# A change to a kernel

A Trainium2 kernel in raw Bass. Each change is traced through the code before it is run; then its result is given, and at the end why.

## The inputs

From the reference program:

~~~python
kernel_name = 'mk_xattn_ffn_d2_seqx_r8_b64c0d'
~~~

The reference program's inputs, by name, type and shape:

~~~text
x: float32 [16, 128, 256]
fside_S2_0: float32 [128]
ctx_2048: float32 [16, 128, 256]
L0_xattn_k: float32 [16, 256]
L0_ffn_W: float32 [256, 256]
L0_ffn_bias: float32 [256]
L0_ffn_rw1: float32 [64, 256]
L0_ffn_rb1: float32 [64]
L0_ffn_rw2: float32 [32, 64]
L0_ffn_rb2: float32 [32]
L0_ffn_A: float32 [16, 16, 256]
L0_ffn_B: float32 [16, 256, 16]
L0_ffn_gates: float32 [16]
L1_xattn_wq: float32 [256, 256]
L1_xattn_bq: float32 [256]
L1_xattn_wkv: float32 [512, 256]
L1_xattn_bkv: float32 [512]
L1_xattn_wp: float32 [256, 256]
L1_xattn_bp: float32 [256]
L1_ffn_router_w: float32 [32, 256]
L1_ffn_expert_bias: float32 [32]
L1_ffn_gate_w: float32 [32, 128, 256]
L1_ffn_up_w: float32 [32, 128, 256]
L1_ffn_down_w: float32 [32, 256, 128]
L1_ffn_shared_gate_w: float32 [128, 256]
L1_ffn_shared_up_w: float32 [128, 256]
L1_ffn_shared_down_w: float32 [256, 128]
~~~

## The kernel

This version passes the check below. Parts that the changes do not touch are left out, as marked.

~~~python
from contextlib import ExitStack
import numpy as np
import concourse.bass as bass
from concourse import mybir
# ... lines 5 to 26 stand in the diff
    ROFF[_n] = (_o, _w)
    _o += _w
NROWS = _o
class Engine:
    def __init__(self, sem):
        self.sem, self.count, self.queue, self.seen = sem, 0, [], {}
    def _waits(self, waits):
        for w in waits:
            if w is None:
                continue
            if isinstance(w, list):
                self._waits(w)
                continue
            sem, val = w
            if self.seen.get(id(sem), 0) < val:
                self.seen[id(sem)] = val
                self.queue.append(lambda e, s=sem, v=val: e.wait_ge(s, v))
    def __call__(self, fn, *waits, inc=True):
        self._waits(waits)
# ... lines 46 to 49 left out
        self.queue.append(lambda e: fn(e).then_inc(self.sem, 1))
        return (self.sem, self.count)
    def dma(self, sem, out, in_, *waits):
        self._waits(waits)
        sem[1] += 16
        self.queue.append(lambda e: e.dma_start(out, in_).then_inc(sem[0], 16))
        return (sem[0], sem[1])
# ... lines 57 to 59 left out
class Ring:
    def __init__(self, slots, last=()):
        self.slots = slots
        self.free = [(i, list(last)) for i in range(len(slots))]
    def take(self):
        i, w = self.free.pop(0)
        return i, self.slots[i], w
    def get(self):
        while not self.free:
            yield
# ... lines 70 to 76 stand in the diff
            return ctx.enter_context(nc.sbuf_tensor(name, shape, dt))
        def sem(name):
            return ctx.enter_context(nc.semaphore(name))
        def dsem(name):
            return [sem(name), 0]
        def ring(name, shape, n, dt=F32):
# ... lines 83 to 89 stand in the diff
        def P(name):
            o, w = OFF[name]
            return pk[:, o:o + w]
        def R(name):
            o, w = ROFF[name]
            return rows[:, o:o + w]
# ... lines 96 to 101 stand in the diff
        xv = a_x.rearrange("b d l -> d b l")
        t_x, t_cT = [None] * 4, [None] * 4
        def load_group(g):
            s = slice(GB * g, GB * g + GB)
            t_x[g] = SP.dma(d_x[g], xs[:, s, :], xv[:, s, :])
# ... lines 107 to 109 left out
        t_pk = SP.dma(d_pk, pk[:, :], a_pack)
# ... lines 111 to 116 left out
        half = sb("half", [128, NE])
# ... lines 118 to 123 left out
        c_h = PO(lambda e: e.memset(half[:, :], 0.5))
# ... lines 125 to 131 left out
        c_lgb = DVE(lambda e: e.tensor_tensor(lgb[:, :], R("rb2"), R("gates"), ALU.add), t_rows)
        small = ring("small", [128, 16], 8)
        def norm(b, src_ready, out_ring):
# ... lines 135 to 145 left out
            t = DVE(lambda e: e.tensor_scalar(o[:, :], xs[:, b, :], mv[:, 0:1], rstd, ALU.subtract, ALU.mult), t, w)
            small.done(si, t)
            return i, o, t
        def transposed(src, t_src):
            pi, p, w = yield from psum.get()
            for c in range(2):
# ... lines 152 to 158 stand in the diff
        wtb = big[:, 1, 1536:1792].bitcast(BF16)
        wsm = sb("wsm", [128, 8])
        wdg = big[:, 1, 1792:2048].rearrange("p (c n) -> p c n", c=2)
        t_wint = []
        t_qp = SP.dma(dsem("d_qp"), big[:, 1, 0:1024], a_qp)
        last = None
        for n in range(2):
            wv = big[:, 1, 512 * n:512 * n + 512].rearrange("p (c i) -> p c i", c=2)
# ... lines 167 to 195 left out
        T = {}
        jobs = []
        def spawn(job):
            jobs.append(job)
        def need(*key):
            while key not in T:
                yield
        def run_jobs():
            while jobs:
                for job in list(jobs):
                    try:
                        next(job)
# ... lines 208 to 221 stand in the diff
            xn_r.done(i, tp)
            vi, vT, wv = yield from vT_r.get()
            yield
            te = AC(lambda e: e.activation(vT[:, :], p[:, 0:256], ACT.Copy), tp, wv)
            psum.done(pi, te)
            T["vT", b] = (vi, vT, te)
        def A2(g, hh, b0):
            if b0 == 0:
                T["kv", g, hh] = yield from kv_r.get()
            ki, kv, wk = T["kv", g, hh]
            for b in (GB * g + b0, GB * g + b0 + 1):
                vi, vT, te = T["vT", b]
# ... lines 234 to 293 left out
        def A4(b):
            g = b // GB
            ai, AT, _ = T["AT", g]
            ui, u, tu = T["u", b]
            t = PO(lambda e: e.tensor_tensor(u[:, :, :], u[:, :, :], AT[:, :, b % GB, :], ALU.add), tu, T["ATt", g])
            if b % GB == GB - 1:
                AT_r.done(ai, t)
            pi, p, tp = yield from transposed(u[:, :, :].rearrange("p c d -> p (c d)"), t)
            u_r.done(ui, tp)
            yield
# ... lines 304 to 315 stand in the diff
            xn_r.done(i, tp)
            vi, xT, wv = yield from xT_r.get()
            yield
            te = AC(lambda e: e.activation(xT[:, :], p[:, 0:256], ACT.Copy), tp, wv)
            psum.done(pi, te)
# ... lines 321 to 323 left out
        def B2(b):
            vi, xT, te = T["xT", b]
# ... lines 326 to 362 left out
            t = DVE(lambda e: e.tensor_scalar(c2, R("iota")[:, 0:16], ixf[:, 0:1], s[:, 0:1], ALU.is_equal, ALU.mult),
                    t, ti)
            t2 = DVE(lambda e: e.tensor_scalar(co, R("iota")[:, 0:16], ixf[:, 1:2], s[:, 1:2], ALU.is_equal, ALU.mult))
# ... lines 366 to 389 left out
        def B4(b):
# ... lines 391 to 393 left out
            for c in range(2):
                PE(lambda e, c=c: e.matmul(p[:, 0:256], xT[:, 128 * c:128 * c + 128],
                                           P("W")[:, 256 * c:256 * c + 256], start=(c == 0), stop=False),
                   w, te, inc=False)
            for c in range(2):
                t = PE(lambda e, c=c: e.matmul(p[:, 0:256], wxT[:, 128 * c:128 * c + 128],
                                               P("B")[:, 256 * c:256 * c + 256], start=False, stop=(c == 1)),
                       tw, inc=(c == 1))
            xT_r.done(vi, t)
            wxT_r.done(wj, t)
            yield
# ... lines 405 to 421 stand in the diff
            t = DVE(lambda e: e.reciprocal(sc[:, 2:3], sc[:, 1:2]), t)
            i, xi, w = yield from xi_r.get()
            t0 = DVE(lambda e: e.tensor_scalar(xi[:, :], src[:, :], sc[:, 2:3], MAGIC, ALU.mult, ALU.add), t, w)
            j, xib, w = yield from xib_r.get()
            t = DVE(lambda e: e.tensor_scalar(xib[:, :], xi[:, :], -MAGIC, None, ALU.add), t0, w)
# ... lines 427 to 430 left out
            for c in range(2):
                t = PE(lambda e, c=c: e.transpose(pb[:, 128 * c:128 * c + 128], xib[:, 128 * c:128 * c + 128], idb[:, :]),
                       t, w, c_idb, inc=(c == 1)) or t
# ... lines 434 to 470 left out
            t = DVE(lambda e: e.tensor_tensor(v[:, :], p2[:, 0:256], R("bv"), ALU.add), t, wv, t_rows)
# ... lines 472 to 488 left out
            t = PO(lambda e: e.tensor_tensor(q[:, :], q[:, :], R("bq"), ALU.add), t)
# ... lines 490 to 562 left out
        def C3(b):
            i, o, t = T["o", b]
            si, sm = T["sm", b]
            k, xiT, t, t0 = yield from quantized(o, t, sm)
            o_r.done(i, t0)
            pi, p, t = yield from int_product(k, xiT, t, 1)
            wi, wt, w = yield from w_r.get()
            yield
            t = DVE(lambda e: e.scalar_tensor_tensor(out=wt[:, :], in0=p[:, 0:256], scalar=sm[:, 1:2], in1=swb[:, 1, :],
                                                     op0=ALU.mult, op1=ALU.mult), t, w)
            psum.done(pi, t)
            sm_r.done(si, t)
            t = DVE(lambda e: e.tensor_tensor(xs[:, b, :], xs[:, b, :], wt[:, :], ALU.add), t, T["xc", b])
            w_r.done(wi, t)
# ... lines 577 to 613 stand in the diff
            yield
            tl = AC(lambda e: e.activation(C_, B_, ACT.Ln), t)
            yield
            t = DVE(lambda e: e.tensor_scalar(B_, B_, -1.0, None, ALU.add), tl)
# ... lines 618 to 718 stand in the diff
        def products():
            for g in range(NB // GB):
                for hh in range(2):
                    for b0 in (0, 2):
                        yield from need("vT", GB * g + b0 + 1)
                        yield from A2(g, hh, b0)
                        yield
        def skips():
# ... lines 727 to 729 left out
        def conv():
            for g in range(NB // GB):
                for hp in range(8):
                    yield from need("kvt", g, hp // 4)
                    for co in range(2):
                        yield from A3(g, hp, co)
                        for _ in range(PACE if g else 0):
                            yield
                T["ATdone", g] = True
# ... lines 739 to 751 stand in the diff
                    yield from f(b)
# ... lines 753 to 791 stand in the diff
        block.gpsimd(PO.run)
        block.vector(DVE.run)
        block.tensor(PE.run)
def kernel(**inputs):
# ... lines 796 to 801 left out
    pack = np.zeros((128, NPACK), f)
    def put(name, m):
        o, w = OFF[name]
        pack[:m.shape[0], o:o + w] = m
    pid = np.arange(128)
# ... lines 807 to 812 left out
    put("rw1", halves(I["L0_ffn_rw1"].T))
    put("rw2", I["L0_ffn_rw2"][:16].T)
    put("W", halves(I["L0_ffn_W"].T))
    put("A", halves(I["L0_ffn_A"].reshape(256, 256).T))
    put("B", halves(I["L0_ffn_B"].transpose(0, 2, 1).reshape(256, 256)))
# ... lines 818 to 827 stand in the diff
    cx = I["ctx_2048"]
    ctxT = np.ascontiguousarray(cx.reshape(16, 128, 2, 128).transpose(3, 2, 0, 1))
    def up(g):
        return g.transpose(0, 2, 1).reshape(-1, 2, 128, 128).transpose(0, 2, 1, 3)
# ... lines 832 to 841 stand in the diff
    build(nc, *args)
    r = run_bass_kernel_spmd(nc, [arrays], core_ids=[0])
    return r.results[0]["out_0"]
~~~

## The check

Each version is built for the chip and then run in the instruction-level simulator with its race detector on. The run must end, and the outputs must be finite and agree with the reference within bounds. A version can fail by a data race, a semaphore race, a deadlock, NaN or inf, wrong values, a read of memory that it has not written, or a refusal by the build. The simulator fills memory that was never written with NaN and refuses most reads of bytes that still belong to an earlier tile.

## Change 1, to the kernel above

~~~diff
--- before.py
+++ after.py
@@ -5,22 +5,27 @@
 F32 = mybir.dt.float32
 BF16 = mybir.dt.bfloat16
 U32 = mybir.dt.uint32
+I32 = mybir.dt.int32
 ALU = mybir.AluOpType
 ACT = mybir.ActivationFunctionType
 AX = mybir.AxisListType
 NB = 16
 NE = 32
+KT = 4
+NT = 95
 GB = 4
 MAGIC = 12582912.0
+WORK = 8300
 PACK = [("ident", 128), ("par", 2), ("cols", 4), ("rw1", 128), ("rw2", 16),
-        ("W", 512), ("A", 512), ("B", 512), ("wk", 512), ("wv", 512), ("rw", 64)]
+        ("W", 512), ("A", 512), ("B", 512), ("wk", 512), ("wv", 512), ("rw", 64),
+        ("before", 128), ("sel", 128), ("low", 128), ("tok", 16), ("code", 8)]
 OFF = {}
 _o = 0
 for _n, _w in PACK:
     OFF[_n] = (_o, _w)
     _o += _w
 NPACK = _o
-ROWS = [("skip", 128), ("bias", 256), ("rb2", 16), ("gates", 16), ("bq", 256), ("bv", 256), ("bp", 256), ("eb", 32), ("iota", 32)]
+ROWS = [("skip", 128), ("bias", 256), ("rb2", 16), ("gates", 16), ("bq", 256), ("bv", 256), ("bp", 256), ("eb", 32), ("iota", 96), ("key", 32)]
 ROFF = {}
 _o = 0
 for _n, _w in ROWS:
@@ -70,7 +75,7 @@
         return self.take()
     def done(self, i, *toks):
         self.free.append((i, list(toks)))
-def build(nc, a_x, a_ctxT, a_tk, a_pack, a_qp, a_rows, a_gu, a_wd, out):
+def build(nc, a_x, a_ctxT, a_tk, a_pack, a_qp, a_rows, a_w, out):
     ctx = ExitStack()
     with ctx:
         def sb(name, shape, dt=F32):
@@ -83,7 +88,6 @@
             return Ring([sb(f"{name}{i}", shape, dt) for i in range(n)])
         PE, DVE, AC, PO, SP = (Engine(sem(n)) for n in ("s_pe", "s_dve", "s_act", "s_pool", "s_sp"))
         xs = sb("xs", [128, NB, 256])
-        cT = sb("cT", [128, 2, NB, 128])
         tk = sb("tk", [128, 16, 256])
         pk = sb("pk", [128, NPACK])
         rows = sb("rows", [128, NROWS])
@@ -96,6 +100,38 @@
         ident = P("ident")
         psum = Ring([ctx.enter_context(nc.psum_tensor(f"ps{i}", [128, 512], F32)) for i in range(6)])
         psO = Ring([ctx.enter_context(nc.psum_tensor(f"po{i}", [128, 512], F32)) for i in range(2)])
+        arena = sb("arena", [128, NE * 768])
+        work = sb("work", [128, WORK])
+        def cutter(base, off=0):
+            at = [off]
+            def carve(shape, dt=F32):
+                n = int(np.prod(shape[1:])) // (2 if dt == BF16 else 1)
+                v = base[0:shape[0], at[0]:at[0] + n]
+                at[0] += n
+                assert at[0] <= base.shape[1], at[0]
+                if dt == BF16:
+                    v = v.bitcast(BF16)
+                if len(shape) == 3:
+                    v = v.rearrange("p (a b) -> p a b", a=shape[1])
+                if len(shape) == 4:
+                    v = v.rearrange("p (a b c) -> p a b c", a=shape[1], b=shape[2])
+                return v
+            def ring_of(shape, n, dt=F32, last=()):
+                return Ring([carve(shape, dt) for _ in range(n)], last)
+            return carve, ring_of
+        carve, aring = cutter(arena)
+        big = carve([128, 2, 4096])
+        z_r = aring([128, 512], 3)
+        AT_r = aring([128, 2, GB, 128], 2)
+        vT_r = aring([128, 256], 9)
+        u_r = aring([128, 2, 128], 6)
+        cT = carve([128, 2, NB, 128])
+        xT_r = aring([128, 256], 4)
+        hb_r = aring([64, 3, 128], 3)
+        wx_r = aring([128, 256], 3)
+        kz_r = aring([128, 2, 2, 128], 3)
+        _, wring = cutter(work)
+        wxT_r = wring([128, 256], 3)
         d_pk, d_rows, d_tk = dsem("d_pk"), dsem("d_rows"), dsem("d_tk")
         d_x = [dsem(f"d_x{g}") for g in range(4)]
         d_cT = [dsem(f"d_cT{g}") for g in range(4)]
@@ -152,7 +188,6 @@
                 t = PE(lambda e, c=c: e.transpose(p[:, 128 * c:128 * c + 128], src[:, 128 * c:128 * c + 128], ident),
                        t_src, w, t_pk, inc=(c == 1))
             return pi, p, t
-        big = sb("big", [128, 2, 4096])
         wint = sb("wint", [128, 2, 2, 256], BF16)
         swb = sb("swb", [128, 2, 256])
         wtmp = big[:, 1, 1024:1536]
@@ -208,14 +243,10 @@
                     except StopIteration:
                         jobs.remove(job)
         xn_r = ring("xn", [128, 256], 3)
-        vT_r = ring("vT", [128, 256], 9)
         kv_r = Ring([big[:, i, :].rearrange("p (c b n) -> p c b n", c=2, b=GB) for i in range(2)])
         kv_r.free[1] = (1, t_wint[0] + t_wint[1])
-        z_r = ring("z", [128, 512], 3)
-        AT_r = ring("AT", [128, 2, GB, 128], 2)
-        u_r = ring("u", [128, 2, 128], 6)
         s_r = ring("s", [128, 2, 16], 2)
-        w_r = ring("w", [128, 256], 2)
+        w_r = wring([128, 256], 2)
         def A1(b):
             i, xn, t = yield from norm(b, t_x[b // GB], xn_r)
             pi, p, tp = yield from transposed(xn, t)
@@ -304,12 +335,8 @@
             t = DVE(lambda e: e.tensor_tensor(xs[:, b, :], p[:, 0:256], xs[:, b, :], ALU.add), tp)
             psum.done(pi, t)
             T["xA", b] = t
-        xT_r = ring("xT", [128, 256], 4)
-        hb_r = ring("hb", [64, 3, 128], 3)
         lg_r = ring("lg", [128, 80], 4)
         ix_r = ring("ix", [128, 8], 3, U32)
-        wx_r = ring("wx", [128, 256], 3)
-        wxT_r = ring("wxT", [128, 256], 3)
         def B1(b):
             i, xn, t = yield from norm(b, T["xA", b], xn_r)
             pi, p, tp = yield from transposed(xn, t)
@@ -405,17 +432,16 @@
             t = DVE(lambda e: e.tensor_tensor(xs[:, b, :], p[:, 0:256], xs[:, b, :], ALU.add), t, T["xb", b])
             psum.done(pi, t)
             T["xB", b] = t
-        xi_r = ring("xi", [128, 256], 2)
-        xib_r = ring("xib", [128, 256], 2, BF16)
-        xiT_r = ring("xiT", [128, 256], 2, BF16)
-        q_r = ring("q", [128, 256], 2)
-        qT_r = ring("qT", [128, 256], 3)
-        kz_r = ring("kz", [128, 2, 2, 128], 3)
-        v_r = ring("v", [128, 256], 3)
-        sm_r = ring("sm", [128, 64], 4)
-        P_r = ring("P", [128, 512], 3)
-        PT_r = ring("PT", [128, 512], 3)
-        o_r = ring("o", [128, 256], 2)
+        xi_r = wring([128, 256], 2)
+        xib_r = wring([128, 256], 2, BF16)
+        xiT_r = wring([128, 256], 2, BF16)
+        q_r = wring([128, 256], 2)
+        qT_r = wring([128, 256], 3)
+        v_r = wring([128, 256], 3)
+        sm_r = wring([128, 64], 4)
+        P_r = wring([128, 512], 3)
+        PT_r = wring([128, 512], 3)
+        o_r = wring([128, 256], 2)
         def quantized(src, t, sc):
             t = DVE(lambda e: e.tensor_reduce(sc[:, 0:1], src[:, :], AX.X, ALU.max, apply_absolute_value=True), t)
             t = DVE(lambda e: e.tensor_scalar(sc[:, 1:2], sc[:, 0:1], 1.0 / 127.0, 1e-8, ALU.mult, ALU.max), t)
@@ -577,37 +603,66 @@
             T["xC", b] = t
         x4 = tk[:, :, :].rearrange("p h n -> p (h n)").rearrange("p (c b t) -> p c b t", c=2, b=NB)
         lg4 = sb("lg4", [128, NB, NE])
-        T["x4"] = []
+        Xd = nc.dram_tensor("xn_rows", (NB * 128, 256), F32, kind="Internal").ap()
+        Ld = nc.dram_tensor("token_list", (128 * NE * 16, 1), F32, kind="Internal").ap()
+        Yd = nc.dram_tensor("y_rows", (NT * 128, 256), F32, kind="Internal").ap()
+        shw = sb("shw", [128, 768])
+        t_shw = SP.dma(dsem("d_shw"), shw[:, :], a_w[NE])
+        d_xn = [dsem(f"d_xn{i}") for i in range(3)]
+        T["xn_rows"] = [None] * 3
         def D1(b):
             i, xn, t = yield from norm(b, T["xC", b], xn_r)
             pi, p, tp = yield from transposed(xn, t)
-            xn_r.done(i, tp)
-            yield
-            te = AC(lambda e: e.activation(x4[:, :, b, :], p[:, 0:256].rearrange("p (c t) -> p c t", c=2), ACT.Copy), tp)
+            T["xn_rows"][i] = SP.dma(d_xn[i], Xd[128 * b:128 * b + 128, :], xn[:, :], t)
+            xn_r.done(i, tp, T["xn_rows"][i])
+            yield
+            te = AC(lambda e: e.activation(x4[:, :, b, :], p[:, 0:256].rearrange("p (c t) -> p c t", c=2), ACT.Copy),
+                    tp, T["conv"])
             psum.done(pi, te)
-            T["x4"] = [te]
             pi, p2, w = yield from psum.get()
             yield
             for c in range(2):
                 t = PE(lambda e, c=c: e.matmul(p2[:, 0:32], x4[:, c, b, :], P("rw")[:, 32 * c:32 * c + 32],
                                                start=(c == 0), stop=(c == 1)), w, te, inc=(c == 1))
             yield
-            t = DVE(lambda e: e.tensor_copy(lg4[:, b, :], p2[:, 0:32]), t)
-            psum.done(pi, t)
-            T["lg4"] = t
-        sc, sb_, ra, rb, rc = (big[:, 0, 512 * i:512 * i + 512] for i in range(5))
-        sc, sb_ = (v.rearrange("p (b e) -> p b e", e=NE) for v in (sc, sb_))
-        m8 = sb("m8", [128, NB, 8])
-        i8 = sb("i8", [128, NB, 8], U32)
-        f8 = sb("f8", [128, NB, 8])
-        den = sb("den", [128, 2, NB])
-        pr = sb("pr", [128, NB, NE])
-        def D2():
-            yield
-            L = lg4[:, :, :].rearrange("p b e -> p (b e)")
-            S = sc[:, :, :].rearrange("p b e -> p (b e)")
-            A_, B_, C_ = ra, rb, rc
-            t = AC(lambda e: e.activation(A_, L, ACT.Abs), T["lg4"], T["conv"])
+            t = DVE(lambda e: e.tensor_copy(lg4[:, b, :], p2[:, 0:32]), t, t_Lz)
+            psum.done(pi, t)
+            T["lg4", b] = t
+            T["x4", b] = te
+        RG = 4
+        rt = sb("rt", [128, 4, RG * NE])
+        m8 = sb("m8", [128, RG, 8])
+        i8 = sb("i8", [128, RG, 8], U32)
+        f8 = sb("f8", [128, RG, 8])
+        den = sb("den", [128, 2, RG])
+        mb = sb("mb", [128, RG * NE], BF16)
+        bef = sb("bef", [128, 128], BF16)
+        oneb = sb("oneb", [128, 128], BF16)
+        cum = sb("cum", [128, NB + 1, NE])
+        key = sb("key", [128, RG, 8])
+        ixl = sb("ixl", [128, NB, KT], U32)
+        ixy = sb("ixy", [128, NB, KT], U32)
+        pk4 = sb("pk4", [128, NB, KT])
+        sm4 = sb("sm4", [128, 3, RG * KT])
+        c_bef = DVE(lambda e: e.tensor_copy(bef[:, :], P("before")), t_pk)
+        c_oneb = PO(lambda e: e.memset(oneb[:, :], 1.0))
+        c_cum = PO(lambda e: e.memset(cum[:, 0, :], 0.0))
+        t_z = PO(lambda e: e.memset(lg4[:, :, :], 0.0))
+        t_Lz = PO.dma(dsem("d_Lz"), Ld.rearrange("(p n) o -> p (n o)", p=128),
+                      lg4[:, :, :].rearrange("p b e -> p (b e)"), t_z)
+        d_L = dsem("d_L")
+        def floor_of(src, dst, tmp, scale, shift, t):
+            t = DVE(lambda e: e.tensor_scalar(tmp, src, scale, -shift, ALU.mult, ALU.add), t)
+            t = DVE(lambda e: e.tensor_scalar(tmp, tmp, MAGIC, None, ALU.add), t)
+            return DVE(lambda e: e.tensor_scalar(dst, tmp, -MAGIC, None, ALU.add), t)
+        def route(g):
+            b0 = RG * g
+            N = RG * NE
+            def v3(v):
+                return v.rearrange("p (b e) -> p b e", e=NE)
+            L = lg4[:, b0:b0 + RG, :].rearrange("p b e -> p (b e)")
+            S, A_, B_, C_ = (rt[:, n, :] for n in range(4))
+            t = AC(lambda e: e.activation(A_, L, ACT.Abs), T["lg4", b0 + RG - 1], t_Lz, T.get(("routed", g - 1)))
             t = AC(lambda e: e.activation(A_, A_, ACT.Exp, scale=-1.0), t)
             yield
             t = DVE(lambda e: e.tensor_scalar(B_, A_, 1.0, None, ALU.add), t)
@@ -618,101 +673,178 @@
             t2 = DVE(lambda e: e.tensor_scalar(S, B_, 0.0, None, ALU.is_equal), t)
             t = DVE(lambda e: e.tensor_scalar(B_, B_, 1e-30, None, ALU.max), t2)
             t = DVE(lambda e: e.reciprocal(B_, B_), t)
+            yield
             t = DVE(lambda e: e.tensor_tensor(C_, C_, B_, ALU.mult), t, tl)
             t = DVE(lambda e: e.tensor_tensor(C_, C_, S, ALU.add), t)
             t = DVE(lambda e: e.tensor_tensor(C_, C_, A_, ALU.mult), t)
             t = DVE(lambda e: e.scalar_tensor_tensor(out=A_, in0=L, scalar=0.0, in1=C_, op0=ALU.max, op1=ALU.add), t)
             yield
-            t = PO(lambda e: e.tensor_tensor(S.rearrange("p (b e) -> p b e", e=NE),
-                                             A_.rearrange("p (b e) -> p b e", e=NE),
-                                             half[:, :].unsqueeze(1).broadcast_to((128, NB, NE)), ALU.pow), t, c_h)
-            ts = t
-            yield
-            t = DVE(lambda e: e.tensor_tensor(sb_[:, :, :], sc[:, :, :],
-                                              R("eb").unsqueeze(1).broadcast_to((128, NB, NE)), ALU.add), t)
-            for b in range(NB):
-                t1 = DVE(lambda e, b=b: e.max(m8[:, b, :], sb_[:, b, :]), t)
-                t2 = DVE(lambda e, b=b: e.max_index(i8[:, b, :], m8[:, b, :], sb_[:, b, :]), t1)
+            t = PO(lambda e: e.tensor_tensor(v3(S), v3(A_), half[:, :].unsqueeze(1).broadcast_to((128, RG, NE)),
+                                             ALU.pow), t, c_h)
+            yield
+            t = DVE(lambda e: e.tensor_tensor(v3(C_), v3(S), R("eb").unsqueeze(1).broadcast_to((128, RG, NE)),
+                                              ALU.add), t)
+            for b in range(RG):
+                t1 = DVE(lambda e, b=b: e.max(m8[:, b, :], v3(C_)[:, b, :]), t)
+            for b in range(RG):
+                t2 = DVE(lambda e, b=b: e.max_index(i8[:, b, :], m8[:, b, :], v3(C_)[:, b, :]), t1)
+            yield
             t = DVE(lambda e: e.tensor_copy(f8[:, :, :], i8[:, :, :]), t2)
-            io = R("iota").unsqueeze(1).broadcast_to((128, NB, NE))
-            A3_, B3_ = (v.rearrange("p (b e) -> p b e", e=NE) for v in (A_, B_))
-            for k in range(4):
-                o = A3_ if k == 0 else B3_
-                t = DVE(lambda e, k=k, o=o: e.tensor_tensor(o, io, f8[:, :, k:k + 1].broadcast_to((128, NB, NE)),
+            io = R("iota")[:, 0:NE].unsqueeze(1).broadcast_to((128, RG, NE))
+            for k in range(KT):
+                o = A_ if k == 0 else B_
+                t = DVE(lambda e, k=k, o=o: e.tensor_tensor(v3(o), io, f8[:, :, k:k + 1].broadcast_to((128, RG, NE)),
                                                           ALU.is_equal), t)
                 if k:
                     t = DVE(lambda e: e.tensor_tensor(A_, A_, B_, ALU.add), t)
-            t = DVE(lambda e: e.tensor_tensor(A_, A_, S, ALU.mult), t)
-            t = DVE(lambda e: e.tensor_reduce(den[:, 0, :], A3_, AX.X, ALU.add), t)
+                yield
+            tm = DVE(lambda e: e.tensor_copy(mb[:, :], A_), t)
+            pi, p, w = yield from psum.get()
+            PE(lambda e: e.matmul(p[:, 0:N], bef[:, :], mb[:, :], start=True, stop=True), tm, w, c_bef, inc=False)
+            tc = PE(lambda e: e.matmul(p[:, N:2 * N], oneb[:, :], mb[:, :], start=True, stop=True), c_oneb)
+            yield
+            t = DVE(lambda e: e.tensor_tensor(S, A_, S, ALU.mult), t)
+            t = DVE(lambda e: e.tensor_reduce(den[:, 0, :], v3(S), AX.X, ALU.add), t)
             t = DVE(lambda e: e.tensor_scalar(den[:, 0, :], den[:, 0, :], 1e-20, None, ALU.add), t)
             t = DVE(lambda e: e.reciprocal(den[:, 1, :], den[:, 0, :]), t)
-            t = DVE(lambda e: e.tensor_tensor(pr[:, :, :], A3_, den[:, 1, :].unsqueeze(2).broadcast_to((128, NB, NE)),
-                                              ALU.mult), t)
-            T["pr"] = t
-        d_gu = [dsem(f"d_gu{i}") for i in range(3)]
-        def D3(e_):
-            gi, gu, wg = yield from gu_r.get()
-            wi, wd, ww = yield from wd_r.get()
-            SP.dma(d_gu[gi], gu[:, :, :], a_gu[e_], wg)
-            tw = SP.dma(d_gu[gi], wd[:, :], a_wd[e_], ww)
-            pend = None
-            def down(n, hi, h, th):
-                for q in range(2):
-                    pi, p, w = yield from psum.get()
-                    for s in range(2):
-                        k = 2 * q + s
-                        t = PE(lambda e, k=k, s=s, p=p: e.matmul(p[:, 256 * s:256 * s + 256],
-                                                                 h[:, 128 * k:128 * k + 128], wd[:, :],
-                                                                 start=True, stop=True), th, w, inc=(s == 1))
-                    if q == 1:
-                        hh_r.done(hi, t)
-                    tl = []
-                    for s in range(2):
-                        b = 4 * n + 2 * q + s
-                        sl = 1.0 if e_ == NE else pr[:, b, e_:e_ + 1]
-                        yield
-                        T["acc", b] = DVE(lambda e, s=s, b=b, p=p, sl=sl: e.scalar_tensor_tensor(
-                            out=xs[:, b, :], in0=p[:, 256 * s:256 * s + 256], scalar=sl, in1=xs[:, b, :],
-                            op0=ALU.mult, op1=ALU.add), t, T["pr"], T.get(("acc", b)))
-                    psum.done(pi, T["acc", b])
-                return t
-            for n in range(4):
-                pg, g, w1 = yield from psum.get()
-                pu, u, w2 = yield from psum.get()
-                yield
-                for m, (dst, w) in enumerate(((g, w1), (u, w2))):
-                    for c in range(2):
-                        t = PE(lambda e, m=m, dst=dst, c=c, n=n: e.matmul(
-                            dst[:, :], gu[:, c, 128 * m:128 * m + 128],
-                            x4[:, c, 4 * n:4 * n + 4, :].rearrange("p b t -> p (b t)"),
-                            start=(c == 0), stop=(c == 1)), w, tw, T["x4"], inc=(c == 1))
-                ci, gc, w = yield from gc_r.get()
-                yield
-                t1 = DVE(lambda e, gc=gc, g=g: e.tensor_scalar(gc[:, :], g[:, :], 7.0, -7.0, ALU.min, ALU.max), t, w)
-                psum.done(pg, t1)
-                cj, uc, w = yield from uc_r.get()
-                t2 = DVE(lambda e, uc=uc, u=u: e.tensor_scalar(uc[:, :], u[:, :], 7.0, -7.0, ALU.min, ALU.max), t, w)
-                psum.done(pu, t2)
-                ei, eg, w = yield from eg_r.get()
-                yield
-                t3 = AC(lambda e, eg=eg, gc=gc: e.activation(eg[:, 0, :], gc[:, :], ACT.Exp, scale=-1.0), t1, w)
-                t3 = AC(lambda e, eg=eg: e.activation(eg[:, 0, :], eg[:, 0, :], ACT.Identity, bias=1.0), t3)
-                yield
-                t4 = PO(lambda e, uc=uc, gc=gc: e.tensor_tensor(uc[:, :], uc[:, :], gc[:, :], ALU.mult), t2)
-                gc_r.done(ci, t4, t3)
-                yield
-                t3 = DVE(lambda e, eg=eg: e.reciprocal(eg[:, 1, :], eg[:, 0, :]), t3)
-                hi, h, w = yield from hh_r.get()
-                th = DVE(lambda e, eg=eg, uc=uc, h=h: e.tensor_tensor(h[:, :], uc[:, :], eg[:, 1, :], ALU.mult),
-                         t3, t4, w)
-                uc_r.done(cj, th)
-                eg_r.done(ei, th)
-                if pend:
-                    yield from down(*pend)
-                pend = (n, hi, h, th)
-            tl = yield from down(*pend)
-            gu_r.done(gi, tl)
-            wd_r.done(wi, tl)
+            tp = DVE(lambda e: e.tensor_tensor(v3(S), v3(S), den[:, 1, :].unsqueeze(2).broadcast_to((128, RG, NE)),
+                                               ALU.mult), t)
+            yield
+            for b in range(RG):
+                t = DVE(lambda e, b=b: e.tensor_tensor(v3(B_)[:, b, :], p[:, NE * b:NE * b + NE],
+                                                       cum[:, b0 + b, :], ALU.add), tc, tp, c_cum, t)
+                t = DVE(lambda e, b=b: e.tensor_tensor(cum[:, b0 + b + 1, :], p[:, N + NE * b:N + NE * b + NE],
+                                                       cum[:, b0 + b, :], ALU.add))
+                if b % 2:
+                    yield
+            psum.done(pi, t)
+            T["cum"] = t
+            t = DVE(lambda e: e.tensor_tensor(v3(B_), v3(B_), R("key")[:, 0:NE].unsqueeze(1)
+                                              .broadcast_to((128, RG, NE)), ALU.add), t)
+            t = DVE(lambda e: e.tensor_tensor(B_, B_, A_, ALU.mult), t)
+            for b in range(RG):
+                t1 = DVE(lambda e, b=b: e.max(key[:, b, :], v3(B_)[:, b, :]), t)
+            yield
+            k4, r4, j4 = (sm4[:, n, :] for n in range(3))
+            e4 = e4all[:, KT * b0:KT * (b0 + RG)]
+            t = DVE(lambda e: e.tensor_scalar(k4.rearrange("p (b k) -> p b k", k=KT), key[:, :, 0:KT], -1.0, None,
+                                              ALU.add), t1)
+            DVE(lambda e: e.tensor_copy(k4all[:, KT * b0:KT * (b0 + RG)], k4), t)
+            t = floor_of(k4, e4, r4, 1.0 / 2048, 2047.0 / 4096, t)
+            yield
+            t = DVE(lambda e: e.scalar_tensor_tensor(out=r4, in0=e4, scalar=-2048.0, in1=k4, op0=ALU.mult,
+                                                     op1=ALU.add), t)
+            t = floor_of(r4, j4, k4, 1.0 / 128, 127.0 / 256, t)
+            t = DVE(lambda e: e.scalar_tensor_tensor(out=k4, in0=e4, scalar=16.0, in1=j4, op0=ALU.mult,
+                                                     op1=ALU.add), t)
+            yield
+            t = DVE(lambda e: e.scalar_tensor_tensor(out=r4, in0=j4, scalar=-128.0, in1=r4, op0=ALU.mult,
+                                                     op1=ALU.add), t)
+            t = DVE(lambda e: e.scalar_tensor_tensor(out=k4, in0=r4, scalar=512.0, in1=k4, op0=ALU.mult,
+                                                     op1=ALU.add), t)
+            t = DVE(lambda e: e.tensor_copy(ixl[:, b0:b0 + RG, :].rearrange("p b k -> p (b k)"), k4), t)
+            yield
+            for b in range(b0, b0 + RG):
+                for k in range(KT):
+                    PO._waits([t, t_Lz, t_pk])
+                    d_L[1] += 16
+                    PO.queue.append(lambda e, b=b, k=k: e.indirect_dma_start(
+                        out=Ld, out_offset=bass.IndirectOffsetOnAxis(ap=ixl[:, b, k:k + 1], axis=0),
+                        in_=P("tok")[:, b:b + 1], in_offset=None).then_inc(d_L[0], 16))
+                yield
+            for k in range(KT):
+                t = DVE(lambda e, k=k: e.tensor_tensor(v3(A_), v3(B_), key[:, :, k:k + 1]
+                                                       .broadcast_to((128, RG, NE)), ALU.is_equal), t)
+                t = DVE(lambda e: e.tensor_tensor(A_, A_, S, ALU.mult), t)
+                t = DVE(lambda e, k=k: e.tensor_reduce(pk4[:, b0:b0 + RG, k], v3(A_), AX.X, ALU.add), t)
+                yield
+            t = DVE(lambda e: e.tensor_scalar(pk4[:, b0:b0 + RG, :], pk4[:, b0:b0 + RG, :], 0.5, None, ALU.mult), t)
+            T["pk4"] = T["routed", g] = t
+        lst = sb("lst", [128, 512])
+        tiles_ = sb("tiles", [128, 2, NE])
+        ccol = sb("ccol", [128, 6, 4])
+        regs = sb("regs", [1, 96], I32)
+        idg = sb("idg", [128, 96], U32)
+        k4all = sb("k4all", [128, NB * KT])
+        e4all = sb("e4all", [128, NB * KT])
+        scan = sb("scan", [128, 2, NE])
+        def places():
+            a, b_ = scan[:, 0, :], scan[:, 1, :]
+            t0 = DVE(lambda e: e.memset(a[:, 0:1], 0.0))
+            t = DVE(lambda e: e.tensor_copy(a[:, 1:NE], tiles_[:, 1, 0:NE - 1]), T["regs"])
+            for k in (1, 2, 4, 8, 16):
+                DVE(lambda e, a=a, b_=b_, k=k: e.tensor_copy(b_[:, 0:k], a[:, 0:k]), t, t0)
+                t = DVE(lambda e, a=a, b_=b_, k=k: e.tensor_tensor(b_[:, k:NE], a[:, k:NE], a[:, 0:NE - k], ALU.add))
+                a, b_ = b_, a
+                yield
+            t = DVE(lambda e: e.tensor_scalar(a, a, 128.0, None, ALU.mult), t)
+            t = DVE(lambda e: e.scalar_tensor_tensor(out=b_, in0=R("iota")[:, 0:NE], scalar=-2048.0, in1=a,
+                                                     op0=ALU.mult, op1=ALU.add), t)
+            X = rt[:, :, :].rearrange("p a b -> p (a b)")
+            X3 = X.rearrange("p (n e) -> p n e", e=NE)
+            for c in range(4):
+                s_ = slice(16 * c, 16 * c + 16)
+                yield
+                t = DVE(lambda e, s_=s_: e.tensor_tensor(
+                    X3, R("iota")[:, 0:NE].unsqueeze(1).broadcast_to((128, 16, NE)),
+                    e4all[:, s_].unsqueeze(2).broadcast_to((128, 16, NE)), ALU.is_equal), t, T["pk4"])
+                yield
+                t = DVE(lambda e: e.tensor_tensor(X3, X3, b_.unsqueeze(1).broadcast_to((128, 16, NE)), ALU.mult), t)
+                yield
+                t = DVE(lambda e, s_=s_: e.tensor_reduce(e4all[:, s_], X3, AX.X, ALU.add), t)
+            t = DVE(lambda e: e.tensor_tensor(ixy[:, :, :].rearrange("p b k -> p (b k)"), k4all[:, :], e4all[:, :],
+                                              ALU.add), t)
+            T["ixy"] = t
+        def dispatch():
+            t_l = SP.dma(dsem("d_l"), lst[:, :], Ld.rearrange("(p n) o -> p (n o)", p=128), (d_L[0], d_L[1]))
+            selT = sel_r.slots[0]
+            lT = sel_r.slots[1]
+            t = floor_of(cum[:, NB, :], tiles_[:, 1, :], tiles_[:, 0, :], 1.0 / 128, -127.0 / 256, T["cum"])
+            x = sel_r.slots[2].rearrange("p (m e) -> p m e", e=NE)
+            tr = tiles_[:, 1, :].unsqueeze(1).broadcast_to((128, 4, NE))
+            sl = [w for _, w in sel_r.free]
+            for n, name in enumerate(("sel", "low")):
+                t = DVE(lambda e, name=name: e.tensor_tensor(x[:, 0:4, :], P(name).rearrange("p (m e) -> p m e", e=NE),
+                                                             tr, ALU.mult), t, sl)
+                t = DVE(lambda e, n=n: e.tensor_reduce(ccol[:, n, :], x[:, 0:4, :], AX.X, ALU.add), t)
+            code = P("code").rearrange("p (n m) -> p n m", m=4)
+            t = DVE(lambda e: e.tensor_tensor(ccol[:, 2, :], ccol[:, 0, :], code[:, 0, :], ALU.is_gt), t)
+            t = DVE(lambda e: e.scalar_tensor_tensor(out=ccol[:, 3, :], in0=ccol[:, 1, :], scalar=1.0,
+                                                     in1=code[:, 0, :], op0=ALU.add, op1=ALU.add), t)
+            t = DVE(lambda e: e.tensor_tensor(ccol[:, 4, :], ccol[:, 3, :], ccol[:, 2, :], ALU.mult), t)
+            t = DVE(lambda e: e.tensor_scalar(ccol[:, 5, :], ccol[:, 4, :], -1.0, None, ALU.add), t)
+            yield
+            SELv = selT[:, 0:384].rearrange("p (m t) -> p m t", m=4)
+            ts = DVE(lambda e: e.tensor_tensor(SELv, R("iota").unsqueeze(1).broadcast_to((128, 4, 96)),
+                                               ccol[:, 5, :].unsqueeze(2).broadcast_to((128, 4, 96)), ALU.is_equal), t)
+            pi, p, w = yield from psum.get()
+            for m in range(4):
+                t = PE(lambda e, m=m: e.transpose(p[:, 128 * m:128 * m + 128], lst[:, 128 * m:128 * m + 128], ident),
+                       t_l, w)
+            yield
+            t = DVE(lambda e: e.tensor_copy(lT, p[:, :]), t, sl)
+            psum.done(pi, t)
+            pi, p2, w = yield from psum.get()
+            for m in range(4):
+                PE(lambda e, m=m: e.matmul(p2[:, 0:96], lT[:, 128 * m:128 * m + 128], SELv[:, m, :],
+                                           start=(m == 0), stop=(m == 3)), t, ts, w, inc=False)
+            for m in range(4):
+                t = PE(lambda e, m=m: e.matmul(p2[0:1, 96:192], code[:, 1, m:m + 1], SELv[:, m, :],
+                                               start=(m == 0), stop=(m == 3)))
+            yield
+            T["idg"] = DVE(lambda e: e.tensor_copy(idg[:, :], p2[:, 0:96]), t)
+            t = DVE(lambda e: e.tensor_copy(regs[:, :], p2[0:1, 96:192]))
+            psum.done(pi, t)
+            T["regs"] = t
+        d_w = [dsem(f"d_w{i}") for i in range(2)]
+        wv_ = arena[:, :].rearrange("p (e n) -> p e n", n=768)
+        early = 20
+        def weights(part, lo, hi, rings):
+            last = [w for r_ in rings for _, w in r_.free]
+            assert all(len(r_.free) == len(r_.slots) for r_ in rings)
+            for e0 in range(lo, hi, 4):
+                T["weights", part] = SP.dma(d_w[part], wv_[:, e0:e0 + 4, :], a_w[e0:e0 + 4].rearrange("e p n -> p e n"),
+                                            last, T["conv"], T["keys"] if part else None)
         def front():
             for b in range(NB):
                 yield from A1(b)
@@ -739,13 +871,23 @@
         def keys():
             for b in range(NB):
                 yield from C0(b)
+            T["keys"] = T["v", NB - 1][2]
         def router():
             for b in range(NB):
                 yield from need("xC", b)
                 yield from need("ATdone", NB // GB - 1)
                 yield from D1(b)
+        def routes():
+            for g in range(NB // RG):
+                yield from need("lg4", RG * g + RG - 1)
+                yield from route(g)
+        def early_weights():
+            yield from need("xA", NB - 1)
+            yield from need("ATdone", NB // GB - 1)
+            yield
+            weights(0, 0, early, (kv_r, z_r, AT_r, vT_r, u_r))
         def tiles(n):
-            for b in range(n, NB, NT):
+            for b in range(n, NB, FLIGHT):
                 yield from need("ATdone", b // GB)
                 yield from need("u", b)
                 for f in (A4, B1, B2, B3, B4, C1):
@@ -753,39 +895,177 @@
                 yield from need("v", b)
                 for f in (C2, C3):
                     yield from f(b)
-        PACE, NT = 3, 4
-        for n in range(NT):
+        PACE, FLIGHT = 3, 4
+        for n in range(FLIGHT):
             spawn(tiles(n))
-        for job in (conv, products, skips, front, keys, router):
+        for job in (conv, products, skips, front, keys, router, routes, early_weights):
             spawn(job())
         run_jobs()
-        cut = [0]
-        flat = big[:, :, :].rearrange("p a n -> p (a n)")
-        def carve(n):
-            o = cut[0]
-            cut[0] += n
-            return flat[:, 2560 + o:2560 + o + n]
-        gu_r = Ring([carve(512).rearrange("p (c n) -> p c n", c=2) for _ in range(3)])
-        wd_r = Ring([carve(256) for _ in range(3)])
-        for r_ in (gu_r, wd_r):
-            r_.free = [(i, [T["conv"]]) for i in range(3)]
-        gc_r = Ring([carve(512) for _ in range(2)])
-        uc_r = Ring([carve(512) for _ in range(2)])
-        eg_r = ring("eg", [128, 2, 512], 2)
-        hh_r = Ring([carve(512) for _ in range(2)])
-        def experts():
-            for e_ in [NE] + list(range(NE)):
-                yield from D3(e_)
-        spawn(D2())
+        weights(1, early, NE, (xT_r, hb_r, wx_r, kz_r))
+        old = [w for r_ in (wxT_r, w_r, xi_r, xib_r, xiT_r, q_r, qT_r, v_r, sm_r, P_r, PT_r, o_r) for _, w in r_.free]
+        _, wring = cutter(work)
+        sel_r = wring([128, 512], 3, last=old)
+        xg_r = wring([128, 256], 6, last=old)
+        xgT_r = wring([128, 256], 3, last=old)
+        cl_r = wring([128, 256], 3, last=old)
+        th_r = wring([128, 2, 128], 3, last=old)
+        hT_r = wring([128, 128], 3, last=old)
+        y_r = wring([128, 256], 3, last=old)
+        d_g = [dsem(f"d_g{i}") for i in range(6)]
+        d_y = [dsem(f"d_y{i}") for i in range(3)]
+        T["y"] = [None] * 3
+        def shared(n):
+            pg, g, w1 = yield from psum.get()
+            pu, u, w2 = yield from psum.get()
+            for m, (dst, w) in enumerate(((g, w1), (u, w2))):
+                for c in range(2):
+                    t = PE(lambda e, m=m, dst=dst, c=c: e.matmul(
+                        dst[:, :], shw[:, 256 * c + 128 * m:256 * c + 128 * m + 128],
+                        x4[:, c, 4 * n:4 * n + 4, :].rearrange("p b t -> p (b t)"),
+                        start=(c == 0), stop=(c == 1)), w, t_shw, T["x4", NB - 1], inc=(c == 1))
+            yield
+            while len(sel_r.free) < 3:
+                yield
+            (ci, gc, w), (cj, uc, w_), (ck, th, w__) = sel_r.take(), sel_r.take(), sel_r.take()
+            t1 = DVE(lambda e: e.tensor_scalar(gc, g[:, :], 7.0, -7.0, ALU.min, ALU.max), t, w)
+            psum.done(pg, t1)
+            t2 = DVE(lambda e: e.tensor_scalar(uc, u[:, :], 7.0, -7.0, ALU.min, ALU.max), w_)
+            psum.done(pu, t2)
+            yield
+            t3 = AC(lambda e: e.activation(th, gc, ACT.Tanh, scale=0.5), t1, w__)
+            t4 = PO(lambda e: e.tensor_tensor(uc, uc, gc, ALU.mult), t2)
+            yield
+            tt = DVE(lambda e: e.scalar_tensor_tensor(out=gc, in0=th, scalar=1.0, in1=uc, op0=ALU.add, op1=ALU.mult),
+                     t3, t4)
+            yield
+            for q in range(2):
+                pi, p, w = yield from psum.get()
+                for s in range(2):
+                    k = 2 * q + s
+                    t = PE(lambda e, k=k, s=s, p=p: e.matmul(p[:, 256 * s:256 * s + 256],
+                                                             gc[:, 128 * k:128 * k + 128], shw[:, 512:768],
+                                                             start=True, stop=True), tt, w)
+                yield
+                b = 4 * n + 2 * q
+                ta = DVE(lambda e, b=b, p=p: e.scalar_tensor_tensor(
+                    out=xs[:, b:b + 2, :].rearrange("p b d -> p (b d)"), in0=p[:, :], scalar=0.5,
+                    in1=xs[:, b:b + 2, :].rearrange("p b d -> p (b d)"), op0=ALU.mult, op1=ALU.add), t)
+                psum.done(pi, ta)
+                T["acc", b] = T["acc", b + 1] = ta
+            sel_r.done(ci, t)
+            sel_r.done(cj, tt)
+            sel_r.done(ck, tt)
+        def expert_tile(n):
+            i, xg, w = yield from xg_r.get()
+            PO._waits([w, T["idg"], T["xn_rows"]])
+            d_g[i][1] += 16
+            PO.queue.append(lambda e: e.indirect_dma_start(
+                out=xg, out_offset=None, in_=Xd,
+                in_offset=bass.IndirectOffsetOnAxis(ap=idg[:, n:n + 1], axis=0)).then_inc(d_g[i][0], 16))
+            tg = (d_g[i][0], d_g[i][1])
+            for _ in range(8):
+                yield
+            pi, p, tp = yield from transposed(xg, tg)
+            xg_r.done(i, tp)
+            j, xgT, w = yield from xgT_r.get()
+            yield
+            t = AC(lambda e: e.activation(xgT, p[:, 0:256], ACT.Copy), tp, w)
+            psum.done(pi, t)
+            pi, p2, w = yield from psum.get()
+            yield
+            PE._waits([T["regs"], t, w, T["weights", 0], T["weights", 1]])
+            box = []
+            PE.queue.append(lambda e: box.append(e.value_load(regs[0:1, n:n + 1], min_val=0,
+                                                              max_val=768 * (NE - 1))))
+            for c in range(2):
+                t = PE(lambda e, c=c: e.matmul(p2[:, 0:256], xgT[:, 128 * c:128 * c + 128],
+                                               arena[:, bass.ds(box[0] + 256 * c, 256)], start=(c == 0),
+                                               stop=(c == 1)), inc=(c == 1))
+            xgT_r.done(j, t)
+            ci, cl, w = yield from cl_r.get()
+            yield
+            t = DVE(lambda e: e.tensor_scalar(cl, p2[:, 0:256], 7.0, -7.0, ALU.min, ALU.max), t, w)
+            psum.done(pi, t)
+            hi, th, w = yield from th_r.get()
+            yield
+            t3 = AC(lambda e: e.activation(th[:, 0, :], cl[:, 0:128], ACT.Tanh, scale=0.5), t, w)
+            t4 = PO(lambda e: e.tensor_tensor(th[:, 1, :], cl[:, 0:128], cl[:, 128:256], ALU.mult), t, w)
+            cl_r.done(ci, t3, t4)
+            yield
+            t = DVE(lambda e: e.scalar_tensor_tensor(out=th[:, 0, :], in0=th[:, 0, :], scalar=1.0, in1=th[:, 1, :],
+                                                     op0=ALU.add, op1=ALU.mult), t3, t4)
+            pi, p3, w = yield from psum.get()
+            yield
+            t = PE(lambda e: e.transpose(p3[:, 0:128], th[:, 0, :], ident), t, w)
+            th_r.done(hi, t)
+            k, hT, w = yield from hT_r.get()
+            yield
+            t = DVE(lambda e: e.tensor_copy(hT, p3[:, 0:128]), t, w)
+            psum.done(pi, t)
+            pi, p4, w = yield from psum.get()
+            yield
+            PE._waits([t, w])
+            PE.queue.append(lambda e: box.append(e.value_load(regs[0:1, n:n + 1], min_val=0,
+                                                              max_val=768 * (NE - 1))))
+            t = PE(lambda e: e.matmul(p4[:, 0:256], hT, arena[:, bass.ds(box[1] + 512, 256)], start=True, stop=True))
+            hT_r.done(k, t)
+            m, y, w = yield from y_r.get()
+            yield
+            t = AC(lambda e: e.activation(y, p4[:, 0:256], ACT.Copy), t, w)
+            psum.done(pi, t)
+            yield
+            T["y"][m] = SP.dma(d_y[m], Yd[128 * n:128 * n + 128, :], y, t)
+            y_r.done(m, T["y"][m])
+        def tile_stream(n):
+            for _ in range(5 * n):
+                yield
+            for m in range(n, NT, EFLIGHT):
+                yield from expert_tile(m)
+        def shareds():
+            for n in range(4):
+                yield from shared(n)
+        EFLIGHT = 6
+        spawn(dispatch())
         run_jobs()
-        spawn(experts())
+        sel_r.free = [(i, [T["regs"]]) for i in range(3)]
+        spawn(shareds())
+        spawn(places())
+        for n in range(EFLIGHT):
+            spawn(tile_stream(n))
         run_jobs()
+        old = [w for r_ in (sel_r, xg_r, xgT_r, cl_r, th_r, hT_r, y_r) for _, w in r_.free]
+        _, wring = cutter(work)
+        NY = 16
+        yb_r = wring([128, 256], NY, last=old)
+        d_b = [dsem(f"d_b{i}") for i in range(NY)]
         d_out = dsem("d_out")
         ov = out.rearrange("b d l -> d b l")
-        for g in range(4):
-            to = SP.dma(d_out, ov[:, GB * g:GB * g + GB, :], xs[:, GB * g:GB * g + GB, :],
-                        [T["acc", b] for b in range(GB * g, GB * g + GB)])
-        SP._waits([to])
+        def combine(b):
+            got = []
+            for k in range(KT):
+                i, yb, w = yield from yb_r.get()
+                PO._waits([w, T["y"], T["ixy"]])
+                d_b[i][1] += 16
+                PO.queue.append(lambda e, i=i, yb=yb, k=k: e.indirect_dma_start(
+                    out=yb, out_offset=None, in_=Yd,
+                    in_offset=bass.IndirectOffsetOnAxis(ap=ixy[:, b, k:k + 1], axis=0)).then_inc(d_b[i][0], 16))
+                got.append((i, yb, (d_b[i][0], d_b[i][1])))
+            for _ in range(6):
+                yield
+            t = T["acc", b]
+            for k, (i, yb, tg) in enumerate(got):
+                t = DVE(lambda e, k=k, yb=yb: e.scalar_tensor_tensor(
+                    out=xs[:, b, :], in0=yb, scalar=pk4[:, b, k:k + 1], in1=xs[:, b, :], op0=ALU.mult, op1=ALU.add),
+                    t, tg, T["pk4"])
+                yb_r.done(i, t)
+            T["done"] = SP.dma(d_out, ov[:, b, :], xs[:, b, :], t)
+        def combines(n):
+            for b in range(n, NB, 4):
+                yield from combine(b)
+        for n in range(4):
+            spawn(combines(n))
+        run_jobs()
+        SP._waits([T["done"]])
         block = ctx.enter_context(nc.Block())
         block.sync(SP.run)
         block.scalar(AC.run)
@@ -818,10 +1098,18 @@
     put("wk", halves(I["L1_xattn_wkv"][:256].T))
     put("wv", halves(I["L1_xattn_wkv"][256:].T))
     put("rw", halves(I["L1_ffn_router_w"].T))
+    put("before", (pid[:, None] < pid[None, :]).astype(f))
+    slot_e = 8 * np.arange(4)[None, :] + pid[:, None] // 16
+    slot_j = pid[:, None] % 16 + 0 * slot_e
+    put("sel", (slot_e[:, :, None] == np.arange(32)).astype(f).reshape(128, 128))
+    put("low", (np.arange(32) < slot_e[:, :, None]).astype(f).reshape(128, 128))
+    put("tok", (128 * np.arange(16)[None, :] + pid[:, None]).astype(f))
+    put("code", np.concatenate([slot_j, 768 * slot_e], 1).astype(f))
     qp = np.concatenate([halves(I["L1_xattn_wq"]), halves(I["L1_xattn_wp"])], 1)
     rows = np.concatenate([I["fside_S2_0"], I["L0_ffn_bias"], I["L0_ffn_rb2"][:16], I["L0_ffn_gates"], I["L1_xattn_bq"],
                            I["L1_xattn_bkv"][256:], I["L1_xattn_bp"], I["L1_ffn_expert_bias"],
-                           np.arange(32, dtype=f)]).astype(f)[None, :]
+                           np.arange(96, dtype=f),
+                           2048 * np.arange(32, dtype=f) + 1]).astype(f)[None, :]
     k = I["L0_xattn_k"]
     kp = np.concatenate([np.zeros((16, 127), f), k], 1)
     tk = np.ascontiguousarray(np.stack([kp[:, 127 - m:127 - m + 256] for m in range(128)]))
@@ -832,10 +1120,10 @@
     gate = np.concatenate([I["L1_ffn_gate_w"], I["L1_ffn_shared_gate_w"][None]])
     upw = np.concatenate([I["L1_ffn_up_w"], I["L1_ffn_shared_up_w"][None]])
     down = np.concatenate([I["L1_ffn_down_w"], I["L1_ffn_shared_down_w"][None]])
-    gu = np.ascontiguousarray(np.concatenate([up(gate), up(upw)], 3))
-    wd = np.ascontiguousarray(down.transpose(0, 2, 1))
+    w_all = np.ascontiguousarray(np.concatenate([np.concatenate([up(gate), up(upw)], 3).reshape(33, 128, 512),
+                                                 down.transpose(0, 2, 1)], 2))
     arrays = {"in_x": np.ascontiguousarray(I["x"]), "in_ctxT": ctxT, "in_tk": tk,
-              "in_pack": pack, "in_qp": qp, "in_rows": rows, "in_gu": gu, "in_wd": wd}
+              "in_pack": pack, "in_qp": qp, "in_rows": rows, "in_w": w_all}
     nc = bacc.Bacc("TRN2", target_bir_lowering=False, num_devices=1)
     args = [nc.dram_tensor(n, v.shape, mybir.dt.from_np(v.dtype), kind="ExternalInput").ap() for n, v in arrays.items()]
     args.append(nc.dram_tensor("out_0", (16, 128, 256), F32, kind="ExternalOutput").ap())
~~~

### Trace

1. Hunks in diff order.
- Constants: `KT`, `NT = 95`, `WORK = 8300`, five new `PACK` fields, `iota` widened to 96, new row `key`.
- `build` takes one weight tensor `a_w`; `cT` leaves its own buffer.
- `arena` [128, 24576] and `work` [128, 8300] are cut into the old rings.
- `big` and the z/AT/vT/u/xT/hb/wx/kz rings move into `arena`; wxT, w and the C rings move into `work`.
- D1 also stores rows to `Xd`; `lg4` is zeroed and used to clear `Ld`.
- `route`, `places`, `dispatch` and `weights` are new: token lists, ranks, tile tables, row indices `ixy`.
- Job list: `routes` and `early_weights` added, `FLIGHT` replaces `NT`.
- Tail: `shared`, `expert_tile` and `combine` replace D2/D3, with semaphores `d_g`, `d_y`, `d_b`, `d_w`.
- Host side: new pack fields, `w_all` of [33, 128, 768].

2. Arena sums in words: big 8192, z to 9728, AT to 11776, vT to 14080, u to 15616, cT to 19712, xT to 20736, hb to 21888, wx to 22656, kz to 24192, of 24576. Work ends at 8192 of 8300 in the first cut, at 6528 in the second, and at 4096 in the third.

3. SBUF per partition in bytes: xs and tk 32768, pk 3310*4 = 13240, rows 1344*4 = 5376, arena 98304, work 33200, giving 182888. wint, swb, xn, lg4 and shw add 12288: 195176. lg, s, ix and small add 2144: 197320. rt, m8/i8/f8, den, mb/bef/oneb and cum add 5408: 202728. key, ixl/ixy/pk4, sm4 and lst add 3136: 205864. tiles, ccol, regs, idg, k4all, e4all and scan add 1888: 207752. A few small tensors (lgb, half, wsm, idb) add about half a KiB. The Trainium skill's SBUF page gives about 208 KiB usable, 212992 bytes. The printed total fits.

4. Early weights cover experts 0 to 19, words 0 to 15360, inside big/z/AT/vT/u. Part 1 starts at 15360, while u slot 5 spans 15360 to 15616 and `u_r` is not in its ring list. Could expert 20 land on a live u? `weights(0, ...)` already made SP wait on every `u_r` token, and `weights(1, ...)` is issued later on the same SP queue. Closed. `cT` is covered by `T["keys"]`, whose DVE add follows the last v product.
The assertion that all early rings are free depends partly on left-out lines (A2s, A3); nothing printed shows it failing.

5. `d_L` is shared by 256 indirect DMAs. Is there a wait on a partial count? The only wait is `(d_L[0], d_L[1])` in `dispatch`, taken after the first `run_jobs()`, hence on the full total. `d_w[part]` and `d_out` are likewise awaited on their last totals. `d_g[i]`, `d_y[m]` and `d_b[i]` go with one slot each, reused only after that slot is released. Closed.

6. Route arithmetic. Key is rank + 2048e + 1. `floor_of(k4, e4, r4, 1/2048, 2047/4096, t)` rounds n + f - 0.49976, with f at most 2047/2048, so it yields n. j is rank//128; the address is 512*(rank%128) + 16e + j, below 65536, the size of `Ld`. In `lst`, column 16e + j is block m = e//8, column 16*(e%8) + j, which matches `slot_e` and `slot_j`. Tile counts use shift -127/256: 0 gives 0, 1 gives 1, 128 gives 1. The maximum is 64 + 31 = 95 = `NT`. Closed.

7. `dispatch`: `p2[:, 0:96]` finishes its group before `p2[0:1, 96:192]` starts. The second start clears bits and leaves data, as the Trainium skill's PSUM page states, and the first group has no later accumulation. The DVE copies wait on the last PE token. Unused tiles get index 0 and expert 0, both written. Closed.

8. Queued lambdas run at Block time: `self.queue.append(lambda e: fn(e).then_inc(self.sem, 1))` runs `fn` only from `DVE.run`, after every generator has ended. So any name a lambda captures without a default takes its final value. In `expert_tile`, `p`, `p2`, `p3`, `p4`, `xg`, `i`, `n` and `box` are each bound once. `shared` passes `p=p` and `k=k`. `combine` passes `i`, `yb` and `k`. `route` binds `b` and `k` by default. Those are safe.

9. `places` binds `a, b_ = scan[:, 0, :], scan[:, 1, :]` and later rebinds in the loop by `a, b_ = b_, a`. Which lambdas capture `a` freely? The first two do: `DVE(lambda e: e.memset(a[:, 0:1], 0.0))` and `DVE(lambda e: e.tensor_copy(a[:, 1:NE], tiles_[:, 1, 0:NE - 1]), T["regs"])`.
The loop runs over (1, 2, 4, 8, 16), five swaps, an odd number. By hand, starting from a = scan0: after k=1 a = scan1, after 2 scan0, after 4 scan1, after 8 scan0, after 16 scan1. The final `a` is scan1.
At execution the memset therefore writes scan[:, 1, 0:1] and the copy writes scan[:, 1, 1:32]. The loop lambdas carry defaults: k=1 has a=scan0, b_=scan1.

10. What does k=1 read? `e.tensor_copy(b_[:, 0:k], a[:, 0:k])` reads scan[:, 0, 0:1]; the add reads scan[:, 0, 0:32]. Does anything write scan0 before then? `scan` appears only in `places`; scan0's first writer is the k=2 step. `sb("scan", ...)` is its own tensor, not a reused region. So the first scan instructions read bytes never written, on every schedule. They also overwrite the shifted counts sitting in scan1.

11. Consequences: k=1 spreads the unwritten fill of scan0 over the whole row of scan1, and it is still spoiled at k=16. The later lambdas, `e.tensor_scalar(a, a, 128.0, ...)` and the `scalar_tensor_tensor` into `b_`, capture the final names scan1 and scan0. They agree with the loop's result, so nothing repairs it. `e4all`, then `ixy` as uint32, then the indirect reads of `Yd` in `combine` would all use that value, and an index could be out of range.

12. Remaining places: `sel_r.free` reset to `T["regs"]` covers the dispatch uses, since the PE products that read them precede it. The `old` lists carry the release tokens into both later cuts of `work`. `T["y"]` holds the last token per slot, and the slots' earlier stores are covered by the same counters. No second fault found.

13. Weighing: the certain fault is the late-bound `a` in `places`. Its first visible event is a read of scan[:, 0, :], which nothing has written. The simulator's fill there is NaN, so a NaN report (E) is the close alternative, but the read itself comes first and the spoiled indices lead out of bounds. The forecast is a failure by reading unwritten memory.

Verdict before the run: it reads memory that it has not written, or goes out of bounds (chance of passing: 4 in 100).

### Result

The version read memory that it had not written, or went out of bounds.

~~~text
RuntimeError: Attempt to read data for sbuf tensor scan (id: 66) accessed memory that's uninitialized
~~~

## Trying a fix

Steps 9 and 10 found this fault. The uninitialized read of tensor `scan` in the message is the k=1 input `scan[:, 0, :]`, left unwritten by the late-bound `a`. The memset and the shifted copy must both capture the first `a`.

~~~diff
--- before.py
+++ after.py
@@ -771,6 +771,6 @@
         def places():
             a, b_ = scan[:, 0, :], scan[:, 1, :]
-            t0 = DVE(lambda e: e.memset(a[:, 0:1], 0.0))
-            t = DVE(lambda e: e.tensor_copy(a[:, 1:NE], tiles_[:, 1, 0:NE - 1]), T["regs"])
+            t0 = DVE(lambda e, a=a: e.memset(a[:, 0:1], 0.0))
+            t = DVE(lambda e, a=a: e.tensor_copy(a[:, 1:NE], tiles_[:, 1, 0:NE - 1]), T["regs"])
             for k in (1, 2, 4, 8, 16):
                 DVE(lambda e, a=a, b_=b_, k=k: e.tensor_copy(b_[:, 0:k], a[:, 0:k]), t, t0)
~~~

The two instructions now fill words 0 and 1 to 31 of `scan[:, 0, :]`, and k=1 waits for both tokens. The later lambdas want the final names, which hold the completed sum in scan1. No storage, wait or count changes. The sums give starts of at most 95 tiles, so `ixy` should stay inside `Yd`. The remaining risk is a fault in `combine`, whose reads may not have run before. Chance of passing: 87 in 100.

The patched version passed the check.

The pass confirms that capturing `a` when the two initial lambdas are made cures the fault in the simulator; the patched version was not run on a chip. The scan now starts from the shifted counts. The patch adds no wait and gives up no overlap or part of the change. Both lambdas were patched in one run, so neither binding was tested alone. The printed code shows no other place with this slip.

## Why change 1 failed

The rule comes from the code: `Engine.__call__` only queues a lambda, so a name left free in it has the value that it holds when the queue runs, after `places()` has ended. The loop lambdas were protected by `a=a, b_=b_`; the two initial ones were not. Before the change `places()` and its swap did not exist.

A chip would be harmed (not run). The code overwrites the real counts at k = 1 with leftover bytes; these flow through `e4all` into `ixy`, which addresses the reads of `Yd`. The combined rows would be wrong, or the addresses out of range.

The trace in hindsight. The forecast was right. Steps 9 and 10 decided it, and they hold.

One step is false. Step 5 says "`d_L` is shared by 256 indirect DMAs"; each `route` call queues `RG` times `KT` = 16, over `NB // RG` = 4 groups, so 64. Its conclusion stands, since the wait uses the total.

Step 4 rested on left-out lines for the ring releases in A2s and A3 and for the assignment of `T["v", ...]`. The patched version keeps those lines and passes, which settles its doubt for the simulator. The out-of-range indices of step 11 were not seen in a run.

To carry over. When instructions are queued as lambdas and run after tracing ends, check every free name in them that is rebound later in the same function, most of all a ping-pong swap after the initial writes; count the swaps to see which half those writes reach.
